# A change to a kernel

A Trainium2 kernel in raw Bass. Each change is traced through the code before it is run; then its result is given, and at the end why.

## The inputs

The reference program's inputs, by name, type and shape:

~~~text
x: float32 [4, 256, 256]
ctx_2048: float32 [4, 256, 256]
g_xattn: float32 [2]
g_ffn: float32 [2]
L0_xattn_w: float32 [256]
L0_xattn_u: float32 [256]
L0_ffn_w_gate: float32 [1024, 256]
L0_ffn_w_up: float32 [1024, 256]
L0_ffn_w_down: float32 [256, 1024]
L1_xattn_Wq: float32 [256, 256]
L1_xattn_Wk: float32 [256, 256]
L1_xattn_Wv: float32 [256, 256]
L1_ffn_gate_w: float32 [64, 256]
L1_ffn_gu_w: float32 [64, 128, 256]
L1_ffn_dp_w: float32 [64, 256, 64]
L1_ffn_sh_gate_w: float32 [64, 256]
L1_ffn_sh_up_w: float32 [64, 256]
L1_ffn_sh_down_w: float32 [256, 64]
L1_ffn_sh_gate1_w: float32 [1, 256]
~~~

## The kernel

This version passes the check below. Parts that the changes do not touch are left out, as marked.

~~~python
from contextlib import ExitStack
import numpy as np
import concourse.bass as bass
from concourse import mybir
F32 = mybir.dt.float32
F16 = mybir.dt.float16
BF16 = mybir.dt.bfloat16
ALU = mybir.AluOpType
ACT = mybir.ActivationFunctionType
AX = mybir.AxisListType
P = 128
B, S, D = 4, 256, 256
NT = B * S
TT = NT // P
HT = TT // 2
HALF = NT // 2
DK = D // P
INNER = 1024
KI = INNER // P
HEADS, HD = 32, 8
GROUPS = HEADS // 4
E, EI = 64, 64
PAIRS = E // 2 + 1
# ... lines 24 to 27 left out
MAGIC = 12582912.0
NEG = -1e38
EXP_LN = "natural_log_exp_and_others"
ACT_SCALE = 16.0
W_SCALE = 64.0
UNSCALE = 1.0 / (ACT_SCALE * W_SCALE)
ROUTING_SCALE = 2.0 ** -6
DOWN_UNSCALE = 1.0 / (ACT_SCALE * W_SCALE * ROUTING_SCALE * W_SCALE)
def bass_flamingo(nc, x_in, ctxT_in, wkv_in, g_in, ffn_in, proj_in, gate_in, gu_in, dp_in,
                  identf_in, identh_in, routing, out):
    with ExitStack() as stack:
# ... lines 39 to 54 left out
        ve = sb("ve", [P, 2, P])
# ... lines 56 to 63 left out
        ctxT = sb("ctxT", [P, DK, NT])
        ctxH = sb("ctxH", [P, DK, NT], F16)
        ctxL = sb("ctxL", [P, DK, NT], F16)
        proj = sb("proj", [P, DK, 3 * D])
        projH = sb("projH", [P, DK, 3 * D], F16)
        projL = sb("projL", [P, DK, 3 * D], F16)
        gate = sb("gate", [P, DK, E + 1])
        gateH = sb("gateH", [P, DK, E + 1], F16)
        gateL = sb("gateL", [P, DK, E + 1], F16)
        kc = sb("kc", [P, HT, D])
        sq = sb("sq", [P, 2, D])
        ss = sb("ss", [P, HT * HEADS])
        rep = sb("rep", [P, 2, HEADS, 4, HD], F16)
        regA = sb("regA", [P, 16384])
        regB = sb("regB", [P, 9856])
        def cut(region, start, words):
            return region[:, start:start + words]
        kT = cut(regA, 0, DK * NT).rearrange("p (h t) -> p h t", h=DK)
        fst = [cut(regA, 2048, 2048), cut(regA, 4096, 2048), cut(regB, 6144, 2048)]
# ... lines 83 to 93 left out
        sgm = cut(regA, 6144, 1024).rearrange("p (b n) -> p b n", b=2)
# ... lines 95 to 98 left out
        route = cut(regA, 14336, NR * HALF).rearrange("p (b n) -> p b n", b=NR)
        accS = cut(regA, 12288, 2048).rearrange("p (h t) -> p h t", h=DK)
        LG = cut(regB, 0, 320).rearrange("p (t e) -> p t e", t=HT)
        zap = cut(regB, 320, 256).rearrange("p (t e) -> p t e", t=HT)
# ... lines 103 to 115 stand in the diff
        fwu = fw[:, 2048:4096].rearrange("p (k n) -> p k n", k=DK)
        fwd = fw[:, 4096:6144].rearrange("p (k n) -> p k n", k=KI)
        xq = cut(regB, 5120, 1024).bitcast(BF16).rearrange("p (k t) -> p k t", k=DK)
        fsg = cut(regB, 6144, 1024)
        fhp = cut(regB, 7168, 1024)
        fz = cut(regB, 8192, 1024)
        hq = cut(regB, 9216, 512).bitcast(BF16).rearrange("p (k t) -> p k t", k=KI)
# ... lines 123 to 132 left out
        so = sb("so", [P, TT])
# ... lines 134 to 141 left out
        def bank(i, n=1):
            return ps[:, 512 * i:512 * (i + n)]
        ld_x = [sem(f"ld_x{i}") for i in range(2)]
        ld_const = sem("ld_const")
        ld_ctx = sem("ld_ctx")
# ... lines 147 to 160 left out
        kT_ready = sem("kT_ready")
# ... lines 162 to 164 left out
        fz_ready = sem("fz_ready")
        fclamped = sem("fclamped")
# ... lines 167 to 174 left out
        x1_done = sem("x1_done")
        qs_ready = sem("qs_ready")
        xz_ready = sem("xz_ready")
        xq_ready = sem("xq_ready")
# ... lines 179 to 183 left out
        hq_ready = sem("hq_ready")
        down_done = sem("down_done")
        x2_done = sem("x2_done")
# ... lines 187 to 190 left out
        proj_read = sem("proj_read")
        sq_read = sem("sq_read")
        kn_ready = sem("kn_ready")
        repH = sem("repH")
        repL = sem("repL")
        rep_turned = sem("rep_turned")
        qk_ready = sem("qk_ready")
# ... lines 198 to 200 left out
        prob_ready = sem("prob_ready")
        pv_done = sem("pv_done")
        oT_ready = sem("oT_ready")
        o_turned = sem("o_turned")
        x3_done = sem("x3_done")
# ... lines 206 to 214 left out
        esilu_done = sem("esilu_done")
        et_done = sem("et_done")
# ... lines 217 to 232 left out
        FETCH_AT = {}
        for c in range(2, NCH + 1):
            p = NW + len(FETCH_AT)
            if p < PAIRS and LAST_USE[p - NW] <= c - 2:
                FETCH_AT[p] = c
        FETCHED = {c: p for p, c in FETCH_AT.items()}
        FIRST_DONE = max(c for c in range(NCH) if CHUNKS[c][1] == 0)
        NORM_TILES = [(0, 4), (4, 8), (0, 4), (4, 8), (0, 4), (4, 6), (6, 8), (0, 4), (4, 8)]
# ... lines 241 to 247 stand in the diff
            return DK * SPLIT_NORMS.index(q)
        ROW_RUNS = [(0, 4), (4, 8), (8, 12), (12, 14), (14, 16)]
        BESIDE = {
            0: [("stats", 5)], 1: [("norm", 5)], 2: [("turn", 5)], 3: [("project", 12)],
            4: [("project", 13)], 5: [("rows", 3), ("stats", 6)], 6: [("norm", 6), ("split", 12)],
            7: [("turn_rows", 12), ("split", 13)], 8: [("turn_rows", 13)], 9: [("turn", 6)],
            10: [("project", 14)], 11: [("project", 15)], 12: [("rows", 4)], 13: [("split", 14), ("split", 15)],
# ... lines 255 to 266 stand in the diff
        block = stack.enter_context(nc.Block())
        @block.sync
        def _(sp):
            for i in range(2):
                sp.dma_start(x[:, HT * i:HT * (i + 1), :], x_rows[:, HT * i:HT * (i + 1), :]).then_inc(ld_x[i], 16)
                if i == 0:
                    sp.dma_start(identf[:, :], identf_in).then_inc(ld_const, 16)
                    sp.dma_start(wkv[:, :, :], wkv_in).then_inc(ld_const, 16)
                    sp.dma_start(gates[:, :], g_in).then_inc(ld_const, 16)
# ... lines 276 to 282 stand in the diff
            def load_pair(p):
                if p >= NS:
                    sp.wait_ge(mwH_ready, p - NS + 1)
                    sp.wait_ge(mwL_ready, p - NS + 1)
                sp.dma_start(mst[:, p % NS, 0:2 * DK * P], gu_in[:, p, :]).then_inc(ld_pair[p % NS], 16)
                sp.dma_start(mst[:, p % NS, 2 * DK * P:PW], dp_in[:, p, :]).then_inc(ld_pair[p % NS], 16)
            def store_routing(h):
                sp.wait_ge(WT_ready, h + 1)
                sp.dma_start(routing[:, h * HALF:(h + 1) * HALF], WT[0:E + 1, :]).then_inc(WT_stored, 16)
                sp.wait_ge(WT_stored, 16 * (h + 1))
            sp.wait_ge(x2_done, TT)
# ... lines 294 to 305 stand in the diff
                if c >= NR:
                    sp.wait_ge(inter_ready, c - NR + 1)
                for i in range(2):
                    row = min(2 * p + i, E)
                    sp.dma_start(route[i * EI:(i + 1) * EI, c % NR, :],
                                 routing[row:row + 1, h * HALF:(h + 1) * HALF].broadcast_to([EI, HALF])
                                 ).then_inc(ld_route[c % NR], 16)
            for h in range(2):
                sp.wait_ge(out_ready, HT * (h + 1))
                sp.dma_start(out_rows[:, HT * h:HT * (h + 1), :], x[:, HT * h:HT * (h + 1), :]).then_inc(out_done, 16)
# ... lines 316 to 325 stand in the diff
                k = kT[:, s, h * CH:(h + 1) * CH].rearrange("p (b n) -> p b n", b=2)
                view = {n: wk[n][:, s, :].rearrange("p (b n) -> p b n", b=2) for n in names}
                pool.wait_ge(scan_done, c + 1)
                nc.gpsimd.tensor_tensor(view["A2"], O[:, :, 0:S], O[:, :, 1:S + 1], ALU.subtract).then_inc(diff_done, 1)
# ... lines 330 to 342 stand in the diff
            def post(ins):
# ... lines 344 to 348 left out
            def first_root(n):
                e = event[0]
                event[0] += 1
                act.wait_ge(var_ready, e + 1)
                post(nc.scalar.activation(lnv[:, 0:n], ve[:, e % 2, 0:n], ACT.Ln))
                settle()
                nc.scalar.activation(root[:, e % 2, 0:n], lnv[:, 0:n], ACT.Exp, scale=-0.5).then_inc(root_ready, 1)
                act.wait_ge(root_ready, e + 1)
            def abs_sum(m):
                act.wait_ge(ld_ffn[m], 16)
                nc.scalar.activation(cut(regB, 0, 2048), fst[m], ACT.Abs,
                                     accum_out=asum[:, m:m + 1]).then_inc(abs_done, 1)
                act.wait_ge(abs_done, m + 1)
            def to_integers(m):
                act.wait_ge(ws_ready, 1)
                nc.scalar.activation(fst[m], fst[m], ACT.Identity, bias=magic[:, 0:1],
                                     scale=rws[:, m:m + 1]).then_inc(fz_ready, 1)
            def drop_magic(m):
# ... lines 367 to 375 stand in the diff
                s = c % 2
                act.wait_ge(den_ready, c + 1)
                post(nc.scalar.activation(wk["A"][:, s, :], wk["EV"][:, s, :], ACT.Ln))
                settle()
                nc.scalar.activation(wk["A"][:, s, :], wk["A"][:, s, :], ACT.Exp, scale=-1.0).then_inc(recip_ready, 1)
            def project(n, src):
                j = n % HT
                act.wait_ge(proj_done, n + 1)
                if n >= HT:
                    act.wait_ge(repL, n - HT + 1)
# ... lines 386 to 388 left out
                nc.scalar.activation(sq[:, n % 2, :], src[:, 0:D], ACT.Square, scale=UNSCALE).then_inc(sq_ready, 1)
# ... lines 390 to 396 left out
            def split(n):
                act.wait_ge(kn_ready, n + 1)
                if n >= 2:
                    act.wait_ge(rep_turned, n - 1)
                keys = n < TT
                dst = rep[:, n % 2, :, 0:4:2, :] if keys else rep[:, n % 2, :, 0:2, :]
                src = kc[:, n % HT, :].rearrange("p (h d) -> p h d", h=HEADS).unsqueeze(2).broadcast_to([P, HEADS, 2, HD])
                nc.scalar.copy(dst, src).then_inc(repH, 1)
            def high_halves(q, b0):
                a, b = NORM_TILES[q]
                act.wait_ge(xn_turned, q + 1)
                for k in range(DK):
                    nc.scalar.copy(hH[:, k, a * P:b * P], bank(b0 + k)[:, 0:(b - a) * P]).then_inc(hH_ready, 1)
            def tokens_to_integers(h):
                for j in range(HT):
                    t = h * HT + j
                    act.wait_ge(qs_ready, h + 1)
                    nc.scalar.activation(xn[:, t, :], xn[:, t, :], ACT.Identity,
                                         bias=magic[:, 0:1], scale=rqs[:, t:t + 1]).then_inc(xz_ready, 1)
            def turned_integers(h, b0):
                act.wait_ge(xn_turned, FFN_NORMS[h] + 1)
                for k in range(DK):
                    nc.scalar.activation(xq[:, k, h * HALF:(h + 1) * HALF], bank(b0 + k), ACT.Identity,
                                         bias=magic[:, 1:2]).then_inc(xq_ready, 1)
            def ffn_silu(t):
                act.wait_ge(gu_done, t + 1)
                if t >= 1:
                    act.wait_ge(hp_done, t)
                nc.scalar.activation(fsg, bank(2, 2), ACT.Silu, scale=sgs[:, t:t + 1]).then_inc(silu_done, 1)
            def ffn_turned(t):
                act.wait_ge(hz_turned, t + 1)
                if t >= 1:
                    act.wait_ge(down_done, t)
                nc.scalar.activation(hq[:, :, :], bank(6, 2).rearrange("p (k t) -> p k t", k=KI), ACT.Identity,
                                     bias=magic[:, 1:2]).then_inc(hq_ready, 1)
            act.wait_ge(ld_const, 64)
            nc.scalar.activation(tg[:, :], gates[:, :], ACT.Tanh).then_inc(tanh_done, 1)
            nc.scalar.preload_act_table_set(EXP_LN)
# ... lines 435 to 464 stand in the diff
            for n in range(HT, TT):
# ... lines 466 to 515 stand in the diff
                    act.wait_ge(pv_done, (u - NE) // 2 + 1)
                nc.scalar.activation(Ex[:, u % NE, :, :], bank(2 * (u % 2), 2).rearrange("p (j n) -> p j n", j=2),
                                     ACT.Exp, scale=float(HD) ** -0.5).then_inc(prob_ready, 1)
            def weights_high(p):
                act.wait_ge(ld_pair[p % NS], 32 * (p // NS + 1))
                if p >= NW:
                    act.wait_ge(edown_done, LAST_USE[p - NW] + 1)
                nc.scalar.activation(mwH[:, p % NW, :], mst[:, p % NS, :], ACT.Copy, scale=W_SCALE).then_inc(mwH_ready, 1)
            def beside(name, i, b0):
# ... lines 525 to 541 left out
                elif name == "turn_weights":
# ... lines 543 to 545 left out
                    nc.scalar.activation(WT[0:E + 1, :], bank(b0)[0:E + 1, :], ACT.Copy,
                                         scale=ROUTING_SCALE).then_inc(WT_ready, 1)
# ... lines 548 to 557 left out
            nc.scalar.preload_act_table(ACT.Silu)
            for c in range(NCH + 1):
                if c < NCH:
                    act.wait_ge(egu_done, c + 1)
                    if c >= 2:
                        act.wait_ge(inter_ready, c - 1)
                    nc.scalar.activation(sgm[:, c % 2, :], bank(4 + 2 * (c % 2)), ACT.Silu, scale=UNSCALE).then_inc(esilu_done, 1)
                if c >= 1:
                    experts_high(c - 1)
                for name, i in BESIDE_EXPERTS.get(c, ()):
                    if name in ("norm", "weigh"):
                        nc.scalar.preload_act_table_set(EXP_LN)
                    beside(name, i, 2)
                    if name in ("norm", "weigh"):
# ... lines 572 to 574 left out
                if c == FIRST_DONE + 2:
                    act.wait_ge(edown_done, FIRST_DONE + 1)
                    for k in range(DK):
                        nc.scalar.copy(accS[:, k, 0:HALF], bank(k)).then_inc(acc_read, 1)
            act.wait_ge(edown_done, NCH)
            nc.scalar.copy(accS[:, 0, HALF:NT], bank(2)).then_inc(acc_read, 1)
        @block.vector
        def _(dve):
# ... lines 583 to 607 left out
            def stats(q):
                a, b = NORM_TILES[q]
                for t in range(a, b):
                    post(V.bn_stats(bn[:, t, :], x[:, t, :]))
                settle()
                for t in range(a, b):
                    post(V.bn_aggr(mv[:, t, :], bn[:, t, :]))
                settle()
                root_begin(mv[:, a:b, 1], b - a, 1.0, LN_EPS)
# ... lines 617 to 670 left out
            def weight_scales():
                dve.wait_ge(abs_summed, 1)
                link(V.tensor_scalar(ws[:, 0:3], bank(7)[:, 0:3], 1.0 / (INNER * D), Q_EPS, ALU.mult, ALU.add))
                post(V.tensor_scalar(wdt[:, :], ws[:, 2:3], tg[:, 1:2], None, ALU.mult))
                V.reciprocal(rws[:, 0:3], ws[:, 0:3]).then_inc(ws_ready, 1)
            def project(n):
                j = n % HT
                dve.wait_ge(sq_ready, n + 1)
                V.tensor_reduce(ss[:, j * HEADS:(j + 1) * HEADS], sq[:, n % 2, :].rearrange("p (h d) -> p h d", h=HEADS),
                                AX.X, ALU.add).then_inc(sq_read, 1)
            def rows_begin(r):
                a, b = ROW_RUNS[r]
                dve.wait_ge(sq_read, b)
                root_begin(ss[:, (a % HT) * HEADS:(a % HT + b - a) * HEADS], (b - a) * HEADS, 1.0 / HD, RMS_EPS)
            def rows_end(r):
                a, b = ROW_RUNS[r]
                root_end((b - a) * HEADS, 1.0)
                dve.wait_ge(proj_read, b)
                for n in range(a, b):
                    rows = kc[:, n % HT, :].rearrange("p (h d) -> p h d", h=HEADS)
                    root = rstd[:, (n - a) * HEADS:(n - a + 1) * HEADS]
# ... lines 692 to 704 stand in the diff
                t = n % TT
                V.tensor_copy(dst[:, :, t * P:(t + 1) * P],
                              src.bitcast(F16).rearrange("p (g t) -> p g t", g=GROUPS)).then_inc(qk_ready, 1)
            def low_halves(q, b0):
                a, b = NORM_TILES[q]
                for k in range(DK):
                    dve.wait_ge(hH_ready, halves_before(q) + k + 1)
                    V.tensor_tensor(hL[:, k, a * P:b * P], bank(b0 + k)[:, 0:(b - a) * P], hH[:, k, a * P:b * P],
                                    ALU.subtract).then_inc(hL_ready, 1)
            def add_y(h):
                for j in range(HT):
                    t = h * HT + j
                    dve.wait_ge(y_turned, (t | 1) + 1)
                    V.scalar_tensor_tensor(x[:, t, :], bank(j // 2)[:, (j % 2) * D:(j % 2 + 1) * D], ntg[:, 0:1],
                                           x[:, t, :], ALU.mult, ALU.add).then_inc(x1_done, 1)
                dve.wait_ge(x1_done, HT * (h + 1))
# ... lines 721 to 730 left out
            def ffn_inner(t):
# ... lines 732 to 742 left out
                V.tensor_scalar(fz, fhp, tiny[:, 4:5], MAGIC, ALU.mult, ALU.add).then_inc(hz_ready, 1)
                settle()
# ... lines 745 to 751 stand in the diff
            post(V.memset(ones[:, :], 1.0))
            post(V.memset(vaug[:, :, :, HD:HD + 1], 1.0))
# ... lines 754 to 763 left out
            norm(1, 1.0)
            dve.wait_ge(tanh_done, 1)
            post(V.tensor_scalar(ntg[:, :], tg[:, :], -1.0, None, ALU.mult))
            post(V.tensor_scalar(tgd[:, :], tg[:, 3:4], DOWN_UNSCALE, None, ALU.mult))
# ... lines 768 to 848 stand in the diff
                o = bank(b0, 2).rearrange("p (h e) -> p h e", e=32)
                link(V.reciprocal(rden[:, :].unsqueeze(2), o[:, :, HD:HD + 1]))
                link(V.tensor_tensor(oat.rearrange("p (h d) -> p h d", h=HEADS), o[:, :, 0:HD],
                                     rden[:, :].unsqueeze(2).broadcast_to([P, HEADS, HD]), ALU.mult))
                V.scalar_tensor_tensor(x[:, t, :], oat, tg[:, 2:3], x[:, t, :], ALU.mult, ALU.add).then_inc(x3_done, 1)
                dve.wait_ge(x3_done, t + 1)
            def logits(h, src):
# ... lines 856 to 865 left out
            def weigh(h):
# ... lines 867 to 878 left out
            def weights_low(p):
                dve.wait_ge(mwH_ready, p + 1)
                V.scalar_tensor_tensor(mwL[:, p % NW, :], mst[:, p % NS, :], W_SCALE, mwH[:, p % NW, :],
                                       ALU.mult, ALU.subtract).then_inc(mwL_ready, 1)
            def beside(name, i, b0):
                if name == "project":
                    project(i)
# ... lines 886 to 893 stand in the diff
                    stats(i)
                elif name == "norm":
                    norm(i, ACT_SCALE)
                elif name == "turn":
# ... lines 898 to 906 left out
            def heads_sum(n):
# ... lines 908 to 911 left out
                V.tensor_copy(oT[:, b % NO, g, :], bank(4 + n % 2)[:, 0:S]).then_inc(oT_ready, 1)
            for n in range(NG + 1):
                if n >= 1:
                    heads_sum(n - 1)
                for name, i in BESIDE.get(n, ()):
                    beside(name, i, 6)
            def experts_residual(h):
                for t in range(HT * h, HT * (h + 1)):
# ... lines 920 to 926 stand in the diff
                    dve.wait_ge(esilu_done, c + 1)
                    V.tensor_tensor(sgm[:, c % 2, :], bank(5 + 2 * (c % 2)), sgm[:, c % 2, :], ALU.mult).then_inc(et_done, 1)
                if c >= 1:
                    dve.wait_ge(inH_ready, d + 1)
                    if d >= 2:
                        dve.wait_ge(edown_done, d - 1)
                    V.tensor_tensor(inL[:, d % 2, :], inter[:, d % 2, :], inH[:, d % 2, :], ALU.subtract).then_inc(inL_ready, 1)
                if c < NCH:
                    dve.wait_ge(et_done, c + 1)
                    dve.wait_ge(ld_route[c % NR], 32 * (c // NR + 1))
                    V.tensor_tensor(inter[:, c % 2, :], route[:, c % NR, :], sgm[:, c % 2, :], ALU.mult).then_inc(inter_ready, 1)
# ... lines 938 to 944 left out
            V.tensor_copy(accS[:, 1, HALF:NT], bank(3)).then_inc(acc_read_v, 1)
            experts_residual(1)
        @block.tensor
        def _(pe):
            T = nc.tensor
            def turn_norm(q, b0):
                a, b = NORM_TILES[q]
                for t in range(a, b):
# ... lines 953 to 956 left out
                    for k in range(DK):
                        mm = T.transpose(bank(b0 + k)[:, (t - a) * P:(t - a + 1) * P], xn[:, t, k * P:(k + 1) * P], identf[:, :])
                mm.then_inc(xn_turned, 1)
            def three_pass(out_ap, wH, wL, aH, aL):
                n = 0
                for k in range(DK):
                    for w, a in ((wH, aH), (wH, aL), (wL, aH)):
                        mm = T.matmul(out_ap, w(k), a(k), start=(n == 0), stop=(n == 3 * DK - 1))
                        n += 1
                return mm
# ... lines 967 to 980 left out
            def turn_rows(n, dst):
                pe.wait_ge(repL, n + 1)
                for g in range(GROUPS):
                    mm = T.transpose(dst.bitcast(F16)[:, g * P:(g + 1) * P],
                                     rep[:, n % 2, 4 * g:4 * g + 4, :, :], identh[:, :])
                mm.then_inc(rep_turned, 1)
            def turn_y(h):
                pe.wait_ge(y_ready, 2 * (h + 1))
                for j in range(HT):
                    for k in range(DK):
                        t = h * HT + j
                        mm = T.transpose(bank(j // 2)[:, (j % 2) * D + k * P:(j % 2) * D + (k + 1) * P],
                                         YN[:, k, t * P:(t + 1) * P], identf[:, :])
                    mm.then_inc(y_turned, 1)
            def widen(t, w, b0):
                for n in range(2):
                    for k in range(DK):
                        mm = T.matmul(bank(b0 + n), xq[:, k, t * P:(t + 1) * P],
                                      w[:, k, n * 512:(n + 1) * 512], start=(k == 0), stop=(k == DK - 1))
                return mm
            def gate_up(t):
                if t >= 1:
                    pe.wait_ge(silu_done, t)
                    pe.wait_ge(hp_done, t)
                widen(t, fwg, 2)
                widen(t, fwu, 4).then_inc(gu_done, 1)
            def turn_hidden(t):
                pe.wait_ge(hz_ready, t + 1)
                for k in range(KI):
                    mm = T.transpose(bank(6 + k // 4)[:, (k % 4) * P:(k % 4 + 1) * P], fz[:, k * P:(k + 1) * P], identf[:, :])
                mm.then_inc(hz_turned, 1)
# ... lines 1012 to 1018 stand in the diff
            turn_norm(1, 2)
# ... lines 1020 to 1096 stand in the diff
            def beside(name, i, b0):
                if name == "project":
                    take(6, (proj_read, i + 1))
                    project(i, bank(6))
# ... lines 1101 to 1107 left out
                elif name == "heads_out":
                    for b in (b0, b0 + 1):
                        take(b, (x3_done, i + 1))
                    pe.wait_ge(oT_ready, GROUPS * (i // 2 + 1))
                    for g in range(GROUPS):
                        mm = T.transpose(bank(b0 + g // 4)[:, (g % 4) * P:(g % 4 + 1) * P],
                                         oT[:, (i // 2) % NO, g, (i % 2) * P:(i % 2 + 1) * P], identf[:, :])
                    mm.then_inc(o_turned, 1)
                elif name == "logits":
                    take(b0, (LG_ready, i + 1))
                    pe.wait_ge(hL_ready, halves_before(7 + i) + DK)
                    for j in range(HT):
                        t = i * HT + j
                        n = 0
                        for k in range(DK):
                            for a in (hH, hL):
                                for w in (gateH, gateL):
                                    mm = T.matmul(bank(b0)[:, j * P:j * P + E + 1], a[:, k, t * P:(t + 1) * P], w[:, k, :],
# ... lines 1126 to 1145 left out
            def weighted_values(n):
# ... lines 1147 to 1150 left out
                for mt in range(2):
                    for j in range(4):
                        u = 2 * n + j // 2
                        mm = T.matmul(bank(4 + n % 2)[32 * j:32 * j + HD + 1, 0:S], vaug[:, 2 * b + mt, 4 * g + j, :],
# ... lines 1155 to 1157 left out
            for n in range(NG + 1):
                if n % GROUPS == 0 and n < NG:
                    pe.wait_ge(qk_ready, TT + 2 * (n // GROUPS + 1) if n >= NG // 2 else TT + HT)
# ... lines 1161 to 1167 left out
            def experts_in(c):
                p, h = CHUNKS[c]
                s = p % NW
                pe.wait_ge(mwH_ready, p + 1)
                pe.wait_ge(mwL_ready, p + 1)
                if h == 1:
                    pe.wait_ge(hL_ready, halves_before(8) + DK)
                if c >= 2:
                    pe.wait_ge(et_done, c - 1)
                for i in range(2):
                    at = lambda k: slice((i * DK + k) * P, (i * DK + k + 1) * P)
                    mm = three_pass(bank(4 + 2 * (c % 2) + i), lambda k: mwH[:, s, at(k)], lambda k: mwL[:, s, at(k)],
                                    lambda k: hH[:, k, h * HALF:(h + 1) * HALF],
                                    lambda k: hL[:, k, h * HALF:(h + 1) * HALF])
                mm.then_inc(egu_done, 1)
            def experts_out(c):
                p, h = CHUNKS[c]
                s = p % NW
                pe.wait_ge(inL_ready, c + 1)
                for k in range(DK):
                    at = slice(2 * DK * P + k * P, 2 * DK * P + (k + 1) * P)
                    for n, (w, a) in enumerate(((mwH, inH), (mwH, inL), (mwL, inH))):
                        mm = T.matmul(bank(2 * h + k), w[:, s, at], a[:, c % 2, :], start=(p == 0 and n == 0),
                                      stop=(p == PAIRS - 1 and n == 2), skip_group_check=True)
                mm.then_inc(edown_done, 1)
            def turn_sums(h):
                pe.wait_ge(acc_read, DK + h)
                for t in range(HT * h, HT * (h + 1)):
                    for k in range(DK):
# ... lines 1197 to 1204 stand in the diff
                if c >= 2:
                    experts_out(c - 2)
                for name, i in BESIDE_EXPERTS.get(c, ()):
                    beside(name, i, 2)
# ... lines 1209 to 1212 left out
def kernel(x, ctx_2048, g_xattn, g_ffn, L0_xattn_w, L0_xattn_u, L0_ffn_w_gate, L0_ffn_w_up, L0_ffn_w_down,
# ... lines 1214 to 1217 left out
    A = np.asarray
    def rows(a):
# ... lines 1220 to 1226 left out
    proj = np.concatenate([rows(A(L1_xattn_Wq).T), rows(kv[0::2].T), rows(kv[1::2].T)], 2)
    gate = rows(np.concatenate([A(L1_ffn_gate_w), A(L1_ffn_sh_gate1_w)], 0).T)
# ... lines 1229 to 1256 left out
~~~

## The check

Each version is built for the chip and then run in the instruction-level simulator with its race detector on. The run must end, and the outputs must be finite and agree with the reference within bounds. A version can fail by a data race, a semaphore race, a deadlock, NaN or inf, wrong values, a read of memory that it has not written, or a refusal by the build. The simulator fills memory that was never written with NaN and refuses most reads of bytes that still belong to an earlier tile.

## Change 1, to the kernel above

~~~diff
--- before.py
+++ after.py
@@ -103,13 +103,13 @@
         ex = cut(regB, 576, 256).rearrange("p (t e) -> p t e", t=HT)
         Wf = cut(regB, 832, HT * (E + 1)).rearrange("p (t e) -> p t e", t=HT)
         oat = cut(regB, 1536, 256)
-        NW = 6
-        NS = 3
+        NW = 8
+        NS = 2
         PW = 2 * DK * P + D
-        mst = cut(regB, 2048, NS * PW).rearrange("p (b n) -> p b n", b=NS)
-        mwH = cut(regB, 2048 + NS * PW, NW * PW // 2).bitcast(F16).rearrange("p (b n) -> p b n", b=NW)
-        mwL = cut(regB, 2048 + NS * PW + NW * PW // 2, NW * PW // 2).bitcast(F16).rearrange("p (b n) -> p b n", b=NW)
-        WT = cut(regB, 2048 + (NS + NW) * PW, HALF)
+        mwH = cut(regB, 2048, NW * PW // 2).bitcast(F16).rearrange("p (b n) -> p b n", b=NW)
+        mwL = cut(regB, 2048 + NW * PW // 2, NW * PW // 2).bitcast(F16).rearrange("p (b n) -> p b n", b=NW)
+        WT = cut(regA, 4096, HALF)
+        mst = cut(regA, 4096 + HALF, NS * PW).rearrange("p (b n) -> p b n", b=NS)
         YN = cut(regB, 0, 2048).rearrange("p (h t) -> p h t", h=DK)
         fw = cut(regB, 2048, 3072).bitcast(BF16)
         fwg = fw[:, 0:2048].rearrange("p (k n) -> p k n", k=DK)
@@ -241,7 +241,6 @@
         FORMER = {2: 0, 3: 1, 4: 2, 5: 3, 6: 3, 7: 4, 8: 6}
         FFN_NORMS = (2, 3)
         SPLIT_NORMS = (4, 5, 6, 7, 8)
-        DOWN_BANK = (0, 1, 0, 1, 0, 0, 0, 0)
         def normed_rows(q):
             return sum(b - a for i, (a, b) in enumerate(NORM_TILES[:q]) if i not in FFN_NORMS)
         def halves_before(q):
@@ -255,12 +254,12 @@
             14: [("turn_rows", 14)], 15: [("turn_rows", 15)], 16: [("heads_out", 0)], 17: [("heads_out", 1)],
             18: [("heads_out", 2)], 19: [("heads_out", 3)], 20: [("stats", 7)], 21: [("norm", 7)],
             22: [("turn", 7)], 23: [("logits", 0)], 24: [("weigh", 0)], 25: [("turn_weights", 0)],
-            26: [("weights", 0)], 27: [("weights", 1)], 28: [("weights", 2), ("heads_out", 4)],
-            29: [("weights", 3), ("heads_out", 5)], 30: [("weights", 4)], 31: [("weights", 5)],
+            26: [("weights", 0)], 27: [("weights", 1), ("weights", 2)], 28: [("weights", 3), ("heads_out", 4)],
+            29: [("weights", 4), ("heads_out", 5)], 30: [("weights", 5), ("weights", 6)], 31: [("weights", 7)],
         }
         BESIDE_EXPERTS = {
-            0: [("heads_out", 7), ("stats", 8)], 1: [("norm", 8)], 2: [("turn", 8)], 3: [("logits", 1)],
-            4: [("weigh", 1), ("turn_weights", 1)],
+            0: [("heads_out", 6)], 1: [("heads_out", 7), ("stats", 8)], 2: [("norm", 8)], 3: [("turn", 8)],
+            4: [("logits", 1)], 5: [("weigh", 1)], 6: [("turn_weights", 1)],
         }
         OUT_BANK = (0, 1, 4, 5)
         NG = B * GROUPS
@@ -276,7 +275,7 @@
                     sp.dma_start(identh[:, :], identh_in).then_inc(ld_const, 16)
             for i in range(3):
                 sp.dma_start(fst[i], ffn_in[:, i, :]).then_inc(ld_ffn[i], 16)
-                if i == 1:
+                if i == 0:
                     sp.dma_start(ctxT[:, :, :], ctxT_in).then_inc(ld_ctx, 16)
             sp.dma_start(proj[:, :, :], proj_in).then_inc(ld_proj, 16)
             sp.dma_start(gate[:, :, :], gate_in).then_inc(ld_proj, 16)
@@ -294,12 +293,12 @@
             for p in range(NS):
                 load_pair(p)
             store_routing(0)
-            for p in range(NS, 2 * NS):
+            for p in range(NS, NW + NS):
                 load_pair(p)
             for c in range(NCH):
                 p, h = CHUNKS[c]
-                for q in range(2 * NS, PAIRS):
-                    if c == (FETCH_AT[q - NS] + NS if q - NS in FETCH_AT else 0):
+                for q in range(NW + NS, PAIRS):
+                    if c == FETCH_AT[q - NS] + 3:
                         load_pair(q)
                 if c == NW:
                     store_routing(1)
@@ -316,10 +315,6 @@
             sp.wait_ge(out_done, 32)
         @block.gpsimd
         def _(pool):
-            def clamp(m):
-                pool.wait_ge(fz_ready, m + 1)
-                nc.gpsimd.tensor_scalar(fst[m], fst[m], MAGIC + 1.0, MAGIC - 1.0,
-                                        ALU.min, ALU.max).then_inc(fclamped, 1)
             def differences(c):
                 h, s = c // 2, c % 2
                 O = st["O"][:, s]
@@ -330,13 +325,17 @@
                 nc.gpsimd.tensor_tensor(view["E2"], k, O[:, :, 1:S + 1], ALU.subtract).then_inc(diff_done, 1)
                 nc.gpsimd.tensor_tensor(view["A"], O[:, :, 0:S], view["NO"], ALU.subtract).then_inc(diff_done, 1)
                 nc.gpsimd.tensor_tensor(view["E"], k, view["NO"], ALU.subtract).then_inc(diff_done, 1)
-            differences(0)
-            differences(1)
-            clamp(0)
-            clamp(1)
-            clamp(2)
-            differences(2)
-            differences(3)
+            def split(n):
+                keys = n < TT
+                pool.wait_ge(repH, n + 1)
+                R = rep[:, n % 2]
+                rows = kc[:, n % HT, :].rearrange("p (h d) -> p h d", h=HEADS).unsqueeze(2).broadcast_to([P, HEADS, 2, HD])
+                hi, lo = (R[:, :, 0:4:2, :], R[:, :, 1:4:2, :]) if keys else (R[:, :, 0:2, :], R[:, :, 2:4, :])
+                nc.gpsimd.tensor_tensor(lo, rows, hi, ALU.subtract).then_inc(repL, 1)
+            for c in range(4):
+                differences(c)
+            for n in range(2 * TT):
+                split(n)
         @block.scalar
         def _(act):
             done = [0]
@@ -367,9 +366,11 @@
                 act.wait_ge(fclamped, m + 1)
                 nc.scalar.activation(fw[:, 2048 * m:2048 * (m + 1)], fst[m], ACT.Identity,
                                      bias=magic[:, 1:2]).then_inc(fw_ready, 1)
-            def exponentials(c):
+            def exponentials(c, which=range(4)):
                 s = c % 2
                 for i, (n, b) in enumerate((("A2", wkv[:, 0, s:s + 1]), ("E2", 0.0), ("A", 0.0), ("E", wkv[:, 1, s:s + 1]))):
+                    if i not in which:
+                        continue
                     act.wait_ge(diff_done, 4 * c + i + 1)
                     nc.scalar.activation(wk[n][:, s, :], wk[n][:, s, :], ACT.Exp, bias=b).then_inc(exp_done, 1)
             def reciprocal_guess(c):
@@ -435,30 +436,35 @@
             first_root(HT)
             first_root(HT)
             act.wait_ge(const_set, 1)
-            for h in range(2):
+            def keys_before_steps(h):
                 act.wait_ge(xn_turned, h + 1)
                 for k in range(DK):
                     nc.scalar.copy(kT[:, k, h * HALF:(h + 1) * HALF], bank(2 * h + k)).then_inc(kT_ready, 1)
-                abs_sum(h)
-            abs_sum(2)
+            keys_before_steps(0)
+            abs_sum(0)
+            keys_before_steps(1)
+            exponentials(0, (0, 1))
             act.wait_ge(ld_ctx, 16)
             nc.scalar.activation(ctxH[:, :, :], ctxT[:, :, :], ACT.Copy, scale=ACT_SCALE).then_inc(splitH, 1)
+            exponentials(0, (2, 3))
+            abs_sum(1)
+            exponentials(1)
+            abs_sum(2)
             act.wait_ge(ld_proj, 32)
             nc.scalar.activation(projH[:, :, :], proj[:, :, :], ACT.Copy, scale=W_SCALE).then_inc(splitH, 1)
             nc.scalar.activation(gateH[:, :, :], gate[:, :, :], ACT.Copy, scale=W_SCALE).then_inc(splitH, 1)
-            exponentials(0)
-            exponentials(1)
+            reciprocal_guess(0)
+            reciprocal_guess(1)
             to_integers(0)
             to_integers(1)
             to_integers(2)
             for n in range(HT):
                 project(n, bank(4 + n % 2))
-            reciprocal_guess(0)
-            reciprocal_guess(1)
+            exponentials(2)
             first_root(HT * HEADS)
-            drop_magic(0)
-            drop_magic(1)
-            drop_magic(2)
+            for m in range(3):
+                drop_magic(m)
+            exponentials(3)
             first_root(HT)
             for n in range(HT):
                 split(n)
@@ -466,50 +472,36 @@
                 project(n, bank(4 + n % 2))
             tokens_to_integers(0)
             turned_integers(0, 2)
+            reciprocal_guess(2)
+            reciprocal_guess(3)
             first_root(HT * HEADS)
-            exponentials(2)
-            for n in range(HT, TT):
-                split(n)
-            exponentials(3)
+            first_root(HT)
+            tokens_to_integers(1)
+            turned_integers(1, 6)
             nc.scalar.preload_act_table(ACT.Silu)
             ffn_silu(0)
-            ffn_silu(1)
-            ffn_turned(0)
-            ffn_silu(2)
-            ffn_turned(1)
-            nc.scalar.preload_act_table_set(EXP_LN)
-            reciprocal_guess(2)
-            reciprocal_guess(3)
-            nc.scalar.preload_act_table(ACT.Silu)
-            ffn_silu(3)
-            ffn_turned(2)
-            nc.scalar.preload_act_table_set(EXP_LN)
-            ffn_turned(3)
-            first_root(HT)
-            first_root(HT)
-            tokens_to_integers(1)
-            high_halves(4, 0)
-            turned_integers(1, 6)
-            nc.scalar.preload_act_table(ACT.Silu)
-            project(TT, bank(0))
-            ffn_silu(4)
-            for n in range(TT + 1, TT + HT):
-                project(n, bank(n % 2))
-            ffn_silu(5)
-            ffn_turned(4)
+            for t in range(TT):
+                if t + 1 < TT:
+                    ffn_silu(t + 1)
+                ffn_turned(t)
+                if t == 0:
+                    split(4)
+                    split(5)
+                elif t in (1, 2):
+                    split(t + 5)
+                elif t == 4:
+                    nc.scalar.preload_act_table_set(EXP_LN)
+                    first_root(HT)
+                    nc.scalar.preload_act_table(ACT.Silu)
+                elif t == 5:
+                    high_halves(4, 0)
+                elif t >= 6:
+                    for n in range(2 * t - 4, 2 * t - 2):
+                        project(n, bank(n % 2))
             nc.scalar.preload_act_table_set(EXP_LN)
             first_root(HT * HEADS)
-            nc.scalar.preload_act_table(ACT.Silu)
-            ffn_silu(6)
-            ffn_turned(5)
-            split(8)
-            split(9)
-            ffn_silu(7)
-            nc.scalar.preload_act_table_set(EXP_LN)
-            ffn_turned(6)
-            split(10)
-            ffn_turned(7)
-            split(11)
+            for n in range(TT, TT + HT):
+                split(n)
             def probabilities(u):
                 act.wait_ge(score_done, u + 1)
                 if u >= NE:
@@ -692,13 +684,6 @@
                     V.tensor_tensor(rows, rows, root.unsqueeze(2).broadcast_to([P, HEADS, HD]),
                                     ALU.mult).then_inc(kn_ready, 1)
                 dve.wait_ge(kn_ready, b)
-            def split(n):
-                keys = n < TT
-                dve.wait_ge(repH, n + 1)
-                R = rep[:, n % 2]
-                rows = kc[:, n % HT, :].rearrange("p (h d) -> p h d", h=HEADS).unsqueeze(2).broadcast_to([P, HEADS, 2, HD])
-                hi, lo = (R[:, :, 0:4:2, :], R[:, :, 1:4:2, :]) if keys else (R[:, :, 0:2, :], R[:, :, 2:4, :])
-                V.tensor_tensor(lo, rows, hi, ALU.subtract).then_inc(repL, 1)
             def turn_rows(n, src):
                 dve.wait_ge(rep_turned, n + 1)
                 dst = KT if n < TT else QT
@@ -745,7 +730,7 @@
                 dve.wait_ge(hz_ready, t + 1)
             def ffn_residual(t):
                 dve.wait_ge(down_done, t + 1)
-                V.scalar_tensor_tensor(x[:, t, :], bank(DOWN_BANK[t])[:, 0:D], so[:, t:t + 1], x[:, t, :],
+                V.scalar_tensor_tensor(x[:, t, :], bank(6)[:, 0:D], so[:, t:t + 1], x[:, t, :],
                                        ALU.mult, ALU.add).then_inc(x2_done, 1)
             post(V.memset(magic[:, 0:1], MAGIC))
             post(V.memset(magic[:, 1:2], -MAGIC))
@@ -768,81 +753,72 @@
             dve.wait_ge(ld_const, 64)
             running_max(0)
             running_max(1)
-            weight_scales()
-            dve.wait_ge(ld_ctx, 16)
-            for i, (lo, hi, src, scale) in enumerate(((ctxL, ctxH, ctxT, ACT_SCALE), (projL, projH, proj, W_SCALE),
-                                                      (gateL, gateH, gate, W_SCALE))):
+            def clamp(m):
+                dve.wait_ge(fz_ready, m + 1)
+                V.tensor_scalar(fst[m], fst[m], MAGIC + 1.0, MAGIC - 1.0, ALU.min, ALU.max).then_inc(fclamped, 1)
+            def low_part(i, lo, hi, src, scale):
                 dve.wait_ge(splitH, i + 1)
                 V.scalar_tensor_tensor(lo[:, :, :], src[:, :, :], scale, hi[:, :, :], ALU.mult,
                                        ALU.subtract).then_inc(splitL, 1)
+            dve.wait_ge(ld_ctx, 16)
+            low_part(0, ctxL, ctxH, ctxT, ACT_SCALE)
             sums(0)
+            weight_scales()
             sums(1)
+            quotient(0)
+            running_max(2)
+            quotient(1)
+            running_max(3)
+            low_part(1, projL, projH, proj, W_SCALE)
+            low_part(2, gateL, gateH, gate, W_SCALE)
+            for m in range(3):
+                clamp(m)
+            add_y(0)
+            stats(2)
             for n in range(HT):
                 project(n)
             rows_begin(0)
-            quotient(0)
-            quotient(1)
-            rows_end(0)
-            add_y(0)
-            stats(2)
-            for n in range(HT):
-                split(n)
-                if n >= 1:
-                    turn_rows(n - 1, bank(6 + (n - 1) % 2))
-            turn_rows(HT - 1, bank(6 + (HT - 1) % 2))
             norm(2, 1.0)
             token_scales(0)
-            running_max(2)
-            running_max(3)
+            rows_end(0)
+            sums(2)
+            for n in range(HT):
+                turn_rows(n, bank(6 + n % 2))
+            sums(3)
             for n in range(HT, TT):
                 project(n)
-            rows_begin(1)
-            rows_end(1)
-            for n in range(HT, TT):
-                split(n)
-                if n >= HT + 1:
-                    turn_rows(n - 1, bank(6 + (n - 1) % 2))
-            turn_rows(TT - 1, bank(6 + (TT - 1) % 2))
-            ffn_inner(0)
-            sums(2)
-            ffn_residual(0)
-            ffn_inner(1)
-            sums(3)
-            ffn_residual(1)
-            ffn_inner(2)
             quotient(2)
             quotient(3)
-            ffn_residual(2)
-            ffn_inner(3)
+            rows_begin(1)
             add_y(1)
             stats(3)
-            ffn_residual(3)
-            dve.wait_ge(x2_done, HT)
-            stats(4)
+            rows_end(1)
             norm(3, 1.0)
             token_scales(1)
-            norm(4, ACT_SCALE)
-            low_halves(4, 0)
-            ffn_inner(4)
+            ffn_inner(0)
+            for t in range(1, TT):
+                ffn_inner(t)
+                ffn_residual(t - 1)
+                if t == 1:
+                    turn_rows(4, bank(0))
+                    turn_rows(5, bank(1))
+                elif t in (2, 3):
+                    turn_rows(t + 4, bank(t % 2))
+                elif t == 4:
+                    dve.wait_ge(x2_done, HT)
+                    stats(4)
+                elif t == 5:
+                    norm(4, ACT_SCALE)
+                elif t == 6:
+                    low_halves(4, 0)
             for n in range(TT, TT + HT):
                 project(n)
+                if n == TT + 1:
+                    ffn_residual(TT - 1)
             rows_begin(2)
-            ffn_inner(5)
-            ffn_residual(4)
             rows_end(2)
-            split(8)
-            ffn_inner(6)
-            ffn_residual(5)
-            turn_rows(8, bank(1))
-            split(9)
-            ffn_inner(7)
-            ffn_residual(6)
-            turn_rows(9, bank(1))
-            split(10)
-            ffn_residual(7)
-            turn_rows(10, bank(1))
-            split(11)
-            turn_rows(11, bank(1))
+            for n in range(TT, TT + HT):
+                turn_rows(n, bank(n % 2))
             dve.wait_ge(x2_done, TT)
             def heads_out(t, b0):
                 dve.wait_ge(o_turned, t + 1)
@@ -886,8 +862,6 @@
                 elif name == "rows":
                     rows_begin(i)
                     rows_end(i)
-                elif name == "split":
-                    split(i)
                 elif name == "turn_rows":
                     turn_rows(i, bank(7))
                 elif name == "stats":
@@ -920,7 +894,6 @@
                     dve.wait_ge(acc_turned, (t | 1) + 1)
                     V.scalar_tensor_tensor(x[:, t, :], bank(OUT_BANK[t // 2])[:, (t % 2) * D:(t % 2 + 1) * D], tgd[:, 0:1],
                                            x[:, t, :], ALU.mult, ALU.add).then_inc(out_ready, 1)
-            heads_out(6, 2)
             for c in range(NCH + 1):
                 d = c - 1
                 if c < NCH:
@@ -1012,7 +985,7 @@
             def narrow(t):
                 pe.wait_ge(hq_ready, t + 1)
                 for k in range(KI):
-                    mm = T.matmul(bank(DOWN_BANK[t])[:, 0:D], hq[:, k, :], fwd[:, k, :], start=(k == 0), stop=(k == KI - 1))
+                    mm = T.matmul(bank(6)[:, 0:D], hq[:, k, :], fwd[:, k, :], start=(k == 0), stop=(k == KI - 1))
                 mm.then_inc(down_done, 1)
             pe.wait_ge(ld_const, 64)
             turn_norm(0, 0)
@@ -1020,77 +993,57 @@
             pe.wait_ge(const_set, 1)
             pe.wait_ge(abs_done, 3)
             T.matmul(bank(7)[:, 0:3], ones[:, :], asum[:, 0:3], start=True, stop=True).then_inc(abs_summed, 1)
+            pe.wait_ge(kT_ready, 4)
+            turn_y(0)
             for n in range(HT):
                 if n >= 2:
                     pe.wait_ge(proj_read, n - 1)
                 project(n, bank(4 + n % 2))
-            pe.wait_ge(kT_ready, 4)
-            turn_y(0)
-            pe.wait_ge(proj_read, HT - 1)
-            project(HT, bank(4))
-            pe.wait_ge(proj_read, HT)
-            project(HT + 1, bank(5))
             pe.wait_ge(ws_ready, 1)
+            turn_norm(2, 2)
             for n in range(HT):
                 if n >= 2:
                     pe.wait_ge(qk_ready, n - 1)
                 turn_rows(n, bank(6 + n % 2))
-            for n in range(HT + 2, TT):
+            for n in range(HT, TT):
                 pe.wait_ge(proj_read, n - 1)
                 project(n, bank(4 + n % 2))
-            turn_norm(2, 2)
-            pe.wait_ge(xq_ready, 2)
+            pe.wait_ge(x1_done, HT)
+            turn_y(1)
+            pe.wait_ge(qk_ready, HT)
+            turn_norm(3, 6)
             pe.wait_ge(fw_ready, 3)
+            pe.wait_ge(xq_ready, 4)
             pe.wait_ge(proj_read, TT)
-            pe.wait_ge(x1_done, HT)
             gate_up(0)
-            for n in range(HT, TT):
-                pe.wait_ge(qk_ready, n - 1)
-                turn_rows(n, bank(6 + n % 2))
-            pe.wait_ge(qk_ready, TT)
-            for t in range(HT):
-                if t + 1 < HT:
+            for t in range(TT):
+                if t + 1 < TT:
                     gate_up(t + 1)
                 if t >= 1:
-                    pe.wait_ge(hq_ready, t)
+                    pe.wait_ge(x2_done, t)
                 turn_hidden(t)
-                if t >= 2:
-                    pe.wait_ge(x2_done, t - 1)
-                if t == HT - 1:
+                narrow(t)
+                if t == 0:
                     pe.wait_ge(x1_done, 2 * HT)
-                narrow(t)
-                if t == HT - 1 - 1:
-                    pe.wait_ge(x2_done, HT - 1)
-                    turn_y(1)
-            pe.wait_ge(hq_ready, HT)
-            turn_norm(3, 6)
-            pe.wait_ge(x2_done, HT)
-            turn_norm(4, 0)
-            pe.wait_ge(xq_ready, 4)
-            gate_up(HT)
+                    turn_rows(4, bank(0))
+                    turn_rows(5, bank(1))
+                elif t in (1, 2):
+                    pe.wait_ge(qk_ready, t + 4)
+                    turn_rows(t + 5, bank((t + 1) % 2))
+                elif t == 5:
+                    pe.wait_ge(qk_ready, TT)
+                    turn_norm(4, 0)
+                elif t >= 6:
+                    for n in range(2 * t - 4, 2 * t - 2):
+                        if n >= TT + 2:
+                            pe.wait_ge(proj_read, n - 1)
+                        project(n, bank(n % 2))
             for n in range(TT, TT + HT):
+                pe.wait_ge(proj_read, TT + HT)
                 if n >= TT + 2:
-                    pe.wait_ge(proj_read, n - 1)
-                project(n, bank(n % 2))
-            for t in range(HT, TT):
-                if t + 1 < TT:
-                    gate_up(t + 1)
-                if t == HT:
-                    pe.wait_ge(proj_read, TT + HT)
-                pe.wait_ge(hq_ready, t)
-                turn_hidden(t)
-                if t > HT:
-                    pe.wait_ge(x2_done, t)
-                narrow(t)
-                if t in (HT + 1, HT + 2):
-                    if t == HT + 2:
-                        pe.wait_ge(qk_ready, TT + 1)
-                    turn_rows(t + 3, bank(1))
-            for n in range(TT + 2, TT + 4):
-                pe.wait_ge(qk_ready, n)
-                turn_rows(n, bank(1))
-            pe.wait_ge(x2_done, TT)
-            reader = {6: (hq_ready, TT), 7: (hq_ready, TT), 2: (prob_ready, 2 * NG), 3: (prob_ready, 2 * NG)}
+                    pe.wait_ge(qk_ready, n - 1)
+                turn_rows(n, bank(n % 2))
+            reader = {6: (x2_done, TT), 7: (hq_ready, TT), 2: (prob_ready, 2 * NG), 3: (prob_ready, 2 * NG)}
             def take(b, sem_value):
                 pe.wait_ge(*reader[b])
                 reader[b] = sem_value
@@ -1197,8 +1150,6 @@
                         mm = T.transpose(bank(OUT_BANK[t // 2])[:, (t % 2) * D + k * P:(t % 2) * D + (k + 1) * P],
                                          accS[:, k, t * P:(t + 1) * P], identf[:, :])
                     mm.then_inc(acc_turned, 1)
-            pe.wait_ge(oT_ready, NG)
-            beside("heads_out", 6, 2)
             for c in range(NCH + 2):
                 if c < NCH:
                     experts_in(c)
~~~

### Trace

1. Hunks in order.
- Layout: NW 8, NS 2; mwH and mwL fill regB 2048..8192; WT and mst move to regA 4096..6144.
- DOWN_BANK is dropped.
- BESIDE and BESIDE_EXPERTS are rescheduled; heads_out 6 goes inside the expert loop.
- SP: ctxT is loaded after fst[0]; the pair loads are re-counted.
- Pool: clamp leaves, split (kc, rep, repH, repL) arrives.
- ACT: exponentials gets `which`; the whole pre-attention order changes.
- DVE: split goes, clamp comes; the order of stats, rows, project and norm changes; ffn_residual reads bank 6.
- DVE and PE: heads_out 6 before the expert loop is removed, on PE with `pe.wait_ge(oT_ready, NG)`.
- PE: narrow writes bank 6; FFN order and waits change.

2. Layout. PW = 2·2·128+256 = 768. mwH takes 8·768/2 = 3072 words, 2048..5120; mwL takes 5120..8192, inside 9856. WT is regA 4096..4608 and mst 4608..6144, ending where `sgm` starts. These are the bytes of fst[1], whose last reader is drop_magic(1), long before x2_done 8. Views of regA on left-out lines cannot be judged. xq, fsg and fhp share mwL's bytes, and weights(0) runs in slot 26, after the FFN.

3. Pair loads. SP loads 0, 1, then 2..9. Load 9 waits for mwH_ready and mwL_ready of 8, reached by ("weights", 7) in slot 31. WT is refilled at c=6 and stored at c=8. No cycle is visible.

4. Pool split. ACT writes the high half after kn_ready n+1 and rep_turned n-1, then repH. Pool waits `repH, n + 1`, subtracts from kc (SBUF, fp32) into rep (F16), and increments repL. `act.wait_ge(repL, n - HT + 1)` guards kc against overwrite. All operands are in SBUF, legal for GpSimd. Pool finishes differences(3) first, which needs running_max(3); DVE issues that before rows_end(0). This closes.

5. Does the path before the first new root event run? DVE: low_part(0) needs splitH 1, given after exponentials(0,(0,1)), which needs Pool's differences(0). sums(0) needs exponentials(0). weight_scales needs abs_done 3, which ACT gives after exponentials(1). quotient(0) needs recip_ready, from reciprocal_guess(0), which needs the den_ready that sums(0) should give. clamp(0..2) follow to_integers. add_y(0) needs turn_y(0), which PE now issues before project(0). No cycle, so the code reaches stats(2).

6. Root events. ACT's first_root(n) takes its event from a counter: `act.wait_ge(var_ready, e + 1)`, then Ln on `ve[:, e % 2, 0:n]` and Exp into `root[:, e % 2, 0:n]`. The width is ACT's own argument, so both engines must list the same widths in the same order. Before the change: DVE used stats(0), stats(1) (4, 4), rows_begin(0) (128), stats(2) (4). ACT used HT, HT, HT*HEADS, HT, which matches.

7. After the change DVE runs `add_y(0)`, `stats(2)`, projects 0..3, `rows_begin(0)`, `norm(2, 1.0)`, `rows_end(0)`. stats(2) calls root_begin(mv[:, 0:4, 1], 4, ...), event 2, width 4. rows_begin(0) is event 3, width 4·32 = 128. ACT runs projects 0..3, exponentials(2), `first_root(HT * HEADS)`, the drop_magic loop, exponentials(3), `first_root(HT)`. So event 2 on ACT has width 128 and event 3 has width 4. The orders disagree.

8. Event 2 by hand. Slot 2 % 2 = 0. Earlier use of ve slot 0 is event 0, stats(0), columns 0..3 only. stats(2) again has four variances. ACT's Ln reads ve[:, 0, 0:128], so columns 4..127 have no writer among the printed calls. Could root_begin's left-out body fill all 128? It is given n = b-a and a four-column source, and the old order never needed more. A memset of ve on a left-out line would be the only other cover; none is printed, and ve has its own tensor, so no other view fills it.

9. Event 3 by hand. Slot 1. DVE writes 128 row sums; ACT computes root[:, 1, 0:4] only. Slot 1's earlier event 1 was also four wide. rows_end(0) calls root_end(128, 1.0), whose rstd is then read at `rstd[:, (n - a) * HEADS:(n - a + 1) * HEADS]`, columns 0..127. Root columns 4..127 of slot 1 are missing too. Even if ve were initialised, keys 0..3 would be scaled by garbage, in all but four heads of row 0.

10. Do the later pairs match? DVE: rows_begin(1) then stats(3), ACT: HT*HEADS then HT. Then stats(4) with ACT's t == 4 first_root(HT), and rows_begin(2) with the last first_root(HT*HEADS). These agree; only the pair at events 2 and 3 is crossed.

11. FFN banks. turn_hidden(t) writes banks 6 and 7 after `pe.wait_ge(x2_done, t)`, so bank 6 has been read by ffn_residual(t-1). narrow(t) waits hq_ready t+1, so ffn_turned has left bank 6. For t=7 DVE issues residual(6) before the projects, and residual(7) after project(9), whose sq_ready 10 comes from ACT's t=6 trip. This closes.

12. Expert entry. PE goes from its attention loop into experts_in(0), which waits only mwH_ready 1 and mwL_ready 1, then writes banks 4 and 5. DVE's heads_sum(31) reads `bank(4 + n % 2)`, bank 5, and increments oT_ready to 32. The removed oT_ready wait ordered that read; heads_out 6 now follows experts_in(0). Lines 1161 to 1167 are left out, but no printed wait orders bank 5. The Trainium skill's PSUM page makes an overlap of TensorE write and VectorE read in one bank an error. This is a likely second fault, far later than event 2.

13. Weighing. The crossed root events come first, on every schedule: the third first_root reads 124 columns of ve that nothing printed writes, and the consumer of event 3 reads root columns never computed. The memory holds NaN, so the symptom could be reported as NaN, but the cause and the first event is the read of unwritten memory. The bank 5 race is ranked second. The forecast is a failure by an unwritten read at event 2.

Verdict before the run: it reads memory that it has not written, or goes out of bounds (chance of passing: 4 in 100).

### Result

The version read memory that it had not written, or went out of bounds.

~~~text
RuntimeError: Attempt to read data for sbuf tensor ve (id: 18) accessed memory that's partially uninitialized
~~~

## Trying a fix

Steps 6 to 9 found it: ve is read partially uninitialized because event 2 is four wide on DVE, 128 on ACT. ACT's widths must swap. Step 12's bank 5 wait returns. Likely `turn_norm(2, 2)` also needs `tokens_to_integers(0)`, behind ACT's `project(4)`, so it follows PE's projects.

~~~diff
--- before.py
+++ after.py
@@ -462,9 +462,9 @@
                 project(n, bank(4 + n % 2))
             exponentials(2)
-            first_root(HT * HEADS)
+            first_root(HT)
             for m in range(3):
                 drop_magic(m)
             exponentials(3)
-            first_root(HT)
+            first_root(HT * HEADS)
             for n in range(HT):
                 split(n)
@@ -1001,5 +1001,4 @@
                 project(n, bank(4 + n % 2))
             pe.wait_ge(ws_ready, 1)
-            turn_norm(2, 2)
             for n in range(HT):
                 if n >= 2:
@@ -1009,4 +1008,5 @@
                 pe.wait_ge(proj_read, n - 1)
                 project(n, bank(4 + n % 2))
+            turn_norm(2, 2)
             pe.wait_ge(x1_done, HT)
             turn_y(1)
@@ -1151,4 +1151,5 @@
                                          accS[:, k, t * P:(t + 1) * P], identf[:, :])
                     mm.then_inc(acc_turned, 1)
+            pe.wait_ge(oT_ready, NG)
             for c in range(NCH + 2):
                 if c < NCH:
~~~

Both engines now list widths 4, 4, 4, 128, 128, 4, 4, 128 before attention. `turn_norm(2, 2)` runs after project(7), so ACT reaches `tokens_to_integers(0)`, and before turn_y(1), whose quotients follow `turned_integers(0, 2)`. The oT_ready wait is met by heads_sum(31) and closes banks 4 to 7. The remaining risk is regA 4096..6144, where a left-out view may overlap mst or WT, and unprinted waits for the new order. A pass is somewhat more likely than not. Chance of passing: 60 in 100.

The patched version passed the check.

The run confirms the swapped widths as the cure: the read of `ve` is gone. It was not run on a chip. The other two changes were not tested alone. Moving `turn_norm(2, 2)` rests on a guess at left-out waits and gives up its place before `turn_rows(0)`; moving `tokens_to_integers(0)` ahead of ACT's splits might also do. The `oT_ready` wait gives up the overlap of `experts_in(0)` with the last `heads_sum`.

## Why change 1 failed

The deciding rule comes from the code: root events pair by order, so both queues must list the same widths in the same order. `act.wait_ge(var_ready, e + 1)` counts events and not widths, so it is met even when they are crossed. Before the change DVE issued `rows_begin(0)` ahead of `stats(2)`, which matched ACT. The values would be wrong on a chip too, since `rows_end(0)` uses roots that event 3 never computes.

The trace in hindsight. The forecast was right, by the right cause; steps 7 and 8 decided it and hold. The result settles the doubt in step 8: no left-out line fills all that ACT reads of `ve` before the read.

Steps 2, 8 and 12 leaned on left-out lines and said so. The ranking in step 13 omitted the likely cycle between `split(2)` and `turn_norm(2, 2)`, which the patched version rules out by its order on PE.

The second fault, bank 5 in step 12, was not shown by any run. The patched version passes with `pe.wait_ge(oT_ready, NG)` back before the expert loop, so whether left-out lines already ordered bank 5 stays open.

To carry over. When work is reordered on two engines that pair events by a running counter, list the events of each engine with their widths and slots, because the semaphore count matches even when the events are crossed.
